# A change to a kernel

A Trainium2 kernel in raw Bass. Each change is traced through the code before it is run; then its result is given, and at the end why.

## The inputs

From the reference program:

~~~python
kernel_name = 'mk_lm_tower_d1_tok_ids4096_r4_e9ab71'
~~~

The reference program's inputs, by name, type and shape:

~~~text
x: int32 [16, 1024]
L0_tok_wte: float32 [1025, 64]
L0_tok_w1: float32 [1024, 64]
L0_tok_b1: float32 [64]
L0_tok_w2: float32 [64, 1024]
L0_tok_b2: float32 [1024]
L0_ffn_W: float32 [1024, 1024]
L0_ffn_bias: float32 [1024]
L0_ffn_A: float32 [16, 16, 1024]
L0_ffn_Bf: float32 [16, 1024, 16]
L0_ffn_coeffs: float32 [16]
L0_ffn_scales: float32 [16]
~~~

## The kernel

This version passes the check below. Parts that the changes do not touch are left out, as marked.

~~~python
import numpy as np
import concourse.bass as bass
from concourse import mybir
from concourse.alu_op_type import AluOpType as ALU
from contextlib import ExitStack
F32 = mybir.dt.float32
F32R = mybir.dt.float32r
I32 = mybir.dt.int32
U32 = mybir.dt.uint32
ACT = mybir.ActivationFunctionType
AX = mybir.AxisListType
P = 128
NSEQ, T, L = 16, 1024, 1024
E = 64
J = 16
VOCAB = 1024
NT = T // P
NE, R = 16, 16
ER = NE * R
KC = L // P
HALF = T // 2
EPS = 1e-5
GAP = 112.0
TOPK = 6
PAD = J
SPAN = PAD + T
XW = 32
NX = 8
def ge(eng, sem, count):
    if not isinstance(count, int) or count > 0:
        eng.wait_ge(sem, count)
def wait_alone(eng, sem, count, passed):
    eng.wait_ge(sem, count)
    if not isinstance(count, int):
        eng.sem_inc(passed, 1)
def tower_kernel(nc, ids, wte, w1, b1, w2, b2, wT, bias, aT, bfT, coeffs, scales,
                 ident, dft, idft, acf, lags, out, force_general=False):
    ctx = ExitStack()
    with ctx:
        def sb(name, shape, dt=F32):
            return ctx.enter_context(nc.sbuf_tensor(name, shape, dt))
        def ps(name, shape):
            return ctx.enter_context(nc.psum_tensor(name, shape, F32))
        def sem(name):
            return ctx.enter_context(nc.semaphore(name))
        xbar_twice = nc.dram_tensor("xbar_twice", (2 * L,), F32, kind="Internal").ap()
# ... lines 47 to 57 left out
        w_hi = sb("w_hi", [P, L], F32R)
        w_lo = sb("w_lo", [P, L], F32R)
# ... lines 60 to 72 left out
        u_hi = [sb(f"u_hi{p}", [P, T], F32R) for p in range(2)]
        u_lo = [sb(f"u_lo{p}", [P, T], F32R) for p in range(2)]
        xT = [sb(f"xT{p}", [P, NT // 2 * P], F32R) for p in range(2)]
        a_sb = [sb(f"a_sb{p}", [P, NT]) for p in range(2)]
        mean_sb = [sb(f"mean_sb{p}", [P, NT]) for p in range(2)]
# ... lines 78 to 96 left out
        obuf = sb("obuf", [P, 4, 2, L])
# ... lines 98 to 117 left out
        def hankel(c):
            tile = (P * c + 512) > L
            return lagged[tile][:, P * c - 512 * tile:P * c - 512 * tile + 512]
        g_hT = odd[:, 0:T]
        o_ps = ps("o_ps", [P, 4, 512])
# ... lines 123 to 126 left out
        def tiles_of(seq, odd_tiles):
            return seq.rearrange("p (j two n) -> p j two n", two=2, n=P)[:, :, odd_tiles, :]
        def pair_bank(bank, odd_tiles):
            return bank[E * odd_tiles:E * odd_tiles + E, :].rearrange("p (j n) -> p j n", n=P)
        def y_view(hh):
            return (mix_ps, sum_ps)[hh][:, 0:4 * (E + 3)].rearrange("p (j two n) -> p j two n", j=2, two=2)
        def in_pairs(rows):
            if len(rows.shape) == 2:
                return rows.rearrange("p (two j) -> p j two", two=2)
            return rows.rearrange("p (two j) n -> p j two n", two=2)
# ... lines 137 to 176 left out
        et_lo_kept = sem("et_lo_kept")
        et_top_kept = sem("et_top_kept")
        et_back_kept = sem("et_back_kept")
        conv_done = sem("conv_done")
        odd_kept = sem("odd_kept")
        shifts_added = sem("shifts_added")
        tanh_done = sem("tanh_done")
        h_done = sem("h_done")
        h_ready = sem("h_ready")
        h_saved = sem("h_saved")
        y_done = sem("y_done")
        prod_ready = sem("prod_ready")
        quad_ready = sem("quad_ready")
        var_ready = sem("var_ready")
        cert_step = sem("cert_step")
        scal_step = sem("scal_step")
        u_ready = sem("u_ready")
        x_step = sem("x_step")
        x_ready = sem("x_ready")
        h_hi_kept = sem("h_hi_kept")
        h_lo_kept = sem("h_lo_kept")
        ut_done = sem("ut_done")
        hi_kept = sem("hi_kept")
        lo_kept = sem("lo_kept")
        xt_done = sem("xt_done")
        xt_kept = sem("xt_kept")
        o_done = sem("o_done")
        oa_kept = sem("oa_kept")
        ov_kept = sem("ov_kept")
        stored = [sem(f"stored{q}") for q in range(4)]
        v_dve = sem("v_dve")
        v_pool = sem("v_pool")
        flag_set = sem("flag_set")
        g_pe, g_dve, g_act, g_pool = sem("g_pe"), sem("g_dve"), sem("g_act"), sem("g_pool")
        g_link = sem("g_link")
        pool_passed, sp_passed, dve_passed = (
            sem(f"{eng}_passed") for eng in ("pool", "sp", "dve"))
        g_table_in, g_stored = sem("g_table_in"), sem("g_stored")
        out_pairs = out.rearrange("s (q i p) o -> (s q) p i o", i=2, p=P)
        out_tiles = out.rearrange("s (i p) o -> (s i) p o", p=P)
        FIRST = 4
        def in_step(k, g, u):
            return isinstance(g, int) and 2 * g + u == k
        def steps(eng, step, after_step0, after_step1):
            for k in range(FIRST):
                step(k // 2, k % 2, True, k >= 1, k >= 2)
                if k == 0:
                    after_step0()
                if k == 1:
                    after_step1()
            with eng.Fori(FIRST // 2, NSEQ // 2) as g:
                step(g, 0, True, True, True)
                step(g, 1, True, True, True)
            for k in range(NSEQ, NSEQ + 2):
                step(k // 2, k % 2, False, k <= NSEQ, True)
        block = ctx.enter_context(nc.Block())
        @block.sync
        def _(sp):
            def load_wT(c):
                sp.dma_start(wT_sb[:, c:c + 2, :], wT[P * c:P * (c + 2), :].rearrange("(c p) n -> p c n", p=P)).then_inc(wT_in[c // 2], 16)
            def row_in(n, row):
                sp.dma_start(extra[n:n + 1, :].bitcast(F32), row.bitcast(F32)).then_inc(row0_in, 16)
# ... lines 239 to 253 left out
                width = L - P * n
                sp.dma_start(lagged[n][:, 0:width].bitcast(F32), bass.AP(xbar_twice.tensor, 512 * n + 1, [[1, P], [1, width]])).then_inc(hankel_in, 16)
            sp.wait_ge(base_hi_set, 2)
            sp.wait_ge(base_lo_set, 2)
            for n, row in ((0, b_hi), (1, b_lo), (5, bias_hi), (6, bias_lo), (7, bias_hi)):
                row_in(n, row)
            sp.wait_ge(g_hi_set, 2)
            for n in (2, 4):
                row_in(n, g_hi)
            sp.wait_ge(g_lo_set, 2)
            row_in(3, g_lo)
            sp.wait_ge(row0_in, 16 * NX)
            for i in range(1, 4):
                sp.dma_start(extra[XW * i:XW * i + NX, :].bitcast(F32), extra[0:NX, :].bitcast(F32)).then_inc(rows_in, 16)
            def step(g, u, front, mid, back):
                if back:
                    c = 2 * (g - 1) + u
                    last = not front and not mid
                    for q in range(3 if last else 4):
                        sp.wait_ge(oa_kept, NT * c + 2 * q + 2)
                        sp.wait_ge(ov_kept, NT * c + 2 * q + 2)
                        sp.dma_start(out_pairs[bass.ds(4 * c + q, 1)].rearrange("a p i o -> (a p) i o"),
                                     obuf[:, q, :, :]).then_inc(stored[q], 16)
                    if last:
                        sp.wait_ge(oa_kept, NT * c + 7)
                        sp.wait_ge(ov_kept, NT * c + 7)
                        sp.dma_start(out_tiles[NT * c + 6], obuf[:, 3, 0, :]).then_inc(stored[3], 16)
                        sp.wait_ge(oa_kept, NT * c + 8)
                        sp.dma_start(out_tiles[NT * c + 7][:, 0:512], obuf[:, 3, 1, 0:512]).then_inc(stored[3], 16)
                        sp.wait_ge(ov_kept, NT * c + 8)
                        sp.dma_start(out_tiles[NT * c + 7][:, 512:L], obuf[:, 3, 1, 512:L]).then_inc(stored[3], 16)
            steps(sp, step, lambda: None, lambda: None)
            for q in range(4):
                sp.wait_ge(stored[q], 16 * (NSEQ + 2 * (q == 3)))
            sp.wait_ge(flag_set, 1)
            need = sp.value_load(flag[0:1, 0:1], min_val=0, max_val=1)
            table = obuf[:, :, :, :].rearrange("p a b n -> p (a b) n")
            with sp.If(need != 0):
                with sp.Fori(0, NSEQ * NT) as t:
                    for n, (src, used, count) in enumerate((
                            (dft, g_dve, 10 * t + 1), (acf, g_pe, 11 * t + 4), (lags, g_pe, 11 * t + 5),
                            (dft, g_dve, 10 * t + 5), (idft, g_pe, 11 * t + 7), (wT, g_pe, 11 * t + 8))):
                        sp.wait_ge(used, count)
                        dst, rows = (table[:, 0, :], src) if n == 2 else (table, src.rearrange("(c p) n -> p c n", p=P))
                        sp.dma_start(dst, rows).then_inc(g_table_in, 16)
                        wait_alone(sp, g_table_in, 96 * t + 16 * n + 16, sp_passed)
                    sp.wait_ge(g_dve, 10 * t + 10)
                    sp.dma_start(out_tiles[bass.ds(t, 1)].rearrange("a p o -> (a p) o"), g_hT[:, :]).then_inc(g_stored, 16)
                    wait_alone(sp, g_stored, 16 * t + 16, sp_passed)
        @block.gpsimd
        def _(pool):
            def gather(s, p, uses):
                ge(pool, et_done, uses)
                pool.tensor_copy(idx_now[p][:, :], ids_sb[:, bass.ds(NT * s, NT)]).then_inc(idx_ready, 1)
                wait_alone(pool, idx_ready, s + 1, pool_passed)
            def gather_rows(p, i):
                pool.indirect_dma_start(
                    gathered[p][:, i, :], None, wte,
                    bass.IndirectOffsetOnAxis(ap=idx_now[p][:, i:i + 1].bitcast(U32), axis=0),
                ).then_inc(rows_gathered[p], 16)
            pool.memset(x_row[:, :, :, :].bitcast(F32), 0.0)
# ... lines 315 to 322 left out
            for i in range(NT):
                gather_rows(0, i)
            def step(g, u, front, mid, back, last=False):
                a, b = 2 * g + u, 2 * g + u - 1
                more = front and not last
                if in_step(1, g, u):
                    pool.wait_ge(half_set, 1)
                    pool.tensor_scalar(minus_half[:, :], minus_half[:, :], 1.0, -0.5, ALU.mult, ALU.add).then_inc(half_set, 1)
                if more:
                    gather(a + 1, 1 - u, a)
                    for i in range(3):
                        gather_rows(1 - u, i)
                if mid:
                    pb = 1 - u
                    wait_alone(pool, var_ready, b + 1, pool_passed)
                    pool.tensor_scalar(var_eps[:, :], var[:, :], 1.0, EPS, ALU.mult, ALU.add).then_inc(scal_step, 1)
                    wait_alone(pool, scal_step, 7 * b + 1, pool_passed)
                    if in_step(1, g, u):
                        pool.wait_ge(half_set, 2)
                    pool.tensor_tensor(inv_std[:, :], var_eps[:, :], minus_half[:, :], ALU.pow).then_inc(scal_step, 1)
                    wait_alone(pool, scal_step, 7 * b + 2, pool_passed)
                    pool.tensor_scalar(a_sb[pb][:, :], inv_std[:, :], 1.0, None, ALU.add).then_inc(scal_step, 1)
                    wait_alone(pool, scal_step, 7 * b + 3, pool_passed)
                    pool.tensor_tensor(a_sq[:, :], a_sb[pb][:, :], a_sb[pb][:, :], ALU.mult).then_inc(scal_step, 1)
                    wait_alone(pool, scal_step, 7 * b + 4, pool_passed)
                    pool.tensor_tensor(var2[:, :], a_sq[:, :], var[:, :], ALU.mult).then_inc(scal_step, 1)
                    wait_alone(pool, scal_step, 7 * b + 5, pool_passed)
                    pool.tensor_scalar(var2_eps[:, :], var2[:, :], 1.0, EPS, ALU.mult, ALU.add).then_inc(scal_step, 1)
                    wait_alone(pool, scal_step, 7 * b + 6, pool_passed)
                    pool.tensor_tensor(beta[:, :], var2_eps[:, :], minus_half[:, :], ALU.pow).then_inc(scal_step, 1)
# ... lines 353 to 378 left out
        def _(act):
# ... lines 380 to 383 left out
            act.dma_start(pad_col[:, :], wte[VOCAB:VOCAB + 1, :].rearrange("a e -> e a")).then_inc(pad_in, 16)
            act.dma_start(bias_row[:, :], bias).then_inc(bias_in, 16)
            act.dma_start(er_ld[:, 0:2], coeffs).then_inc(small_in, 16)
            act.dma_start(er_ld[:, 2:4], scales).then_inc(small_in, 16)
# ... lines 388 to 394 left out
            nc.scalar.copy(shift_hi[:, :, :], w1_ld).then_inc(shift_hi_set, 1)
            nc.scalar.copy(w_hi[0:E + 1, :], w2c[:, :]).then_inc(base_hi_set, 1)
            act.wait_ge(bias_in, 16)
            nc.scalar.copy(bias_hi, bias_row[:, :]).then_inc(base_hi_set, 1)
            act.wait_ge(pad_conv_done, 1)
            nc.scalar.copy(odd[0:E, 0:1], conv_ps[0:E, 0:1]).then_inc(pad_conv_kept, 1)
            def tile_out(c, pc, i):
                q = i // 2
                if i % 2 == 0:
                    ge(act, stored[q], 16 * c)
                act.wait_ge(o_done, NT * c + i + 1)
                nc.scalar.activation(obuf[:, q, i % 2, 0:512], o_ps[:, 2 * (i % 2), :], ACT.Identity,
                                     bias=mean_sb[pc][:, i:i + 1], scale=a_sb[pc][:, i:i + 1]).then_inc(oa_kept, 1)
            def step(g, u, front, mid, back):
                a, b, c = 2 * g + u, 2 * g + u - 1, 2 * (g - 1) + u
                pb = 1 - u
                def keep_et_hi():
                    act.wait_ge(et_done, a + 1)
                    for odd_tiles in range(2):
                        nc.scalar.copy(tiles_of(et_hl[u][0:E, PAD:SPAN], odd_tiles),
                                       pair_bank(et_ps, odd_tiles)).then_inc(et_hi_kept, 1)
                def keep_et_back():
                    act.wait_ge(et_hi_kept, 2 * a + 2)
                    nc.scalar.copy(et_hh[u][E:P, PAD + 8:PAD + 8 + T], et_hl[u][0:E, PAD:SPAN].bitcast(F32)).then_inc(et_back_kept, 1)
                def keep_odd(hh):
                    act.wait_ge(conv_done, 2 * a + hh + 1)
                    ge(act, shifts_added, 2 * a + hh)
                    n = HALF - hh
                    nc.scalar.copy(odd[0:E, HALF * hh + 1:HALF * hh + 1 + n], conv_ps[E:P, 0:n]).then_inc(odd_kept, 1)
                def take_tanh(hh):
                    act.wait_ge(shifts_added, 2 * a + hh + 1)
                    rows = slice(E * hh, E * (hh + 1))
                    nc.scalar.activation(hT[u][rows, 0:HALF], hT[u][rows, 0:HALF], ACT.Tanh,
                                         bias=b1_col[rows, 0:1]).then_inc(tanh_done, 1)
                def keep_h_hi(n):
                    act.wait_ge(tanh_done, 2 * b + 2)
                    dst, src = ((u_hi[pb][0:E, 0:HALF], hT[pb][0:E, 0:HALF]), (hT[pb][E:P, HALF:T].bitcast(F32R), hT[pb][E:P, 0:HALF]),
                                (u_hi[pb][0:E, HALF:T], hT[pb][E:P, 0:HALF]))[n]
                    nc.scalar.copy(dst, src).then_inc(h_hi_kept, 1)
                def keep_h_rows():
                    act.wait_ge(h_done, b + 1)
                    ge(act, h_saved, b)
                    nc.scalar.copy(in_pairs(h_row[:, :, 0:E]),
                                   sum_ps[:, :].rearrange("p (j two e) -> p j two e", two=2, e=E)).then_inc(h_ready, 1)
                if mid and not front:
                    keep_h_rows()
                if back:
                    tile_out(c, u, 0)
                if mid and front and not in_step(1, g, u):
                    keep_h_rows()
                if front:
# ... lines 446 to 459 left out
                if in_step(1, g, u):
                    act.wait_ge(row0_in, 16 * 5)
                    act.wait_ge(g_done, 1)
                    nc.scalar.copy(w_hi[E:P, :], o_ps[0:E, 0:2, :].rearrange("p a n -> p (a n)")).then_inc(g_hi_set, 1)
                    nc.scalar.copy(g_hi, o_ps[E:E + 1, 0:2, :].rearrange("p a n -> p (a n)")).then_inc(g_hi_set, 1)
                if front:
                    keep_odd(0)
                if mid and not front:
                    keep_h_hi(0)
                if back:
                    tile_out(c, u, 4)
                if front:
                    take_tanh(0)
                if mid and not front:
                    keep_h_hi(1)
                if back:
                    tile_out(c, u, 5)
                if mid and not front:
                    keep_h_hi(2)
                if back and not front and not mid:
                    tile_out(c, u, 6)
                if front and not in_step(1, g, u):
                    keep_odd(1)
                if mid:
                    act.wait_ge(ut_done, b + 1)
                    for odd_tiles in range(2):
                        nc.scalar.copy(tiles_of(u_hi[pb][E:P, :], odd_tiles), pair_bank(sum_ps, odd_tiles)).then_inc(hi_kept, 1)
                    act.wait_ge(xt_done, b + 1)
                    nc.scalar.copy(xT[pb][:, :], et_ps[:, :]).then_inc(xt_kept, 1)
                if in_step(1, g, u):
                    keep_odd(1)
                if front:
                    take_tanh(1)
                if back and (front or mid):
                    tile_out(c, u, 6)
                if back:
                    tile_out(c, u, 7)
            steps(act, step, lambda: None, lambda: None)
            act.wait_ge(flag_set, 1)
            need = act.value_load(flag[0:1, 0:1], min_val=0, max_val=1)
            with act.If(need != 0):
                with act.Fori(0, NSEQ * NT) as t:
                    act.wait_ge(g_pe, 11 * t + 1)
                    nc.scalar.copy(g_hT[0:E + 1, 0:P], mix_ps[0:E + 1, 0:P]).then_inc(g_act, 1)
                    act.wait_ge(g_pe, 11 * t + 3)
                    nc.scalar.copy(hT[1][:, :], o_ps[:, 2:4, :].rearrange("p a n -> p (a n)")).then_inc(g_act, 1)
                    act.wait_ge(g_pe, 11 * t + 4)
                    spec = gathered[0][:, :, :].rearrange("p i n -> p (i n)")
                    nc.scalar.copy(spec, o_ps[:, 0:2, :].rearrange("p a n -> p (a n)"))
                    nc.scalar.activation(gathered[1][:, :, :].rearrange("p i n -> p (i n)"),
                                         o_ps[:, 0:2, :].rearrange("p a n -> p (a n)"), ACT.Square).then_inc(g_act, 1)
                    act.wait_ge(g_dve, 10 * t + 4)
                    nc.scalar.activation(g_row[:, 16:16 + TOPK], g_row[:, 8:8 + TOPK], ACT.Exp, bias=g_row[:, 3:4],
                                         accum_out=g_row[:, 2:3]).then_inc(g_act, 1)
                    act.wait_ge(g_pe, 11 * t + 6)
                    nc.scalar.copy(hT[1][:, :], o_ps[:, 2:4, :].rearrange("p a n -> p (a n)")).then_inc(g_act, 1)
                    act.wait_ge(g_pe, 11 * t + 7)
                    nc.scalar.copy(gathered[1][:, :, :].rearrange("p i n -> p (i n)"),
                                   o_ps[:, 0:2, :].rearrange("p a n -> p (a n)")).then_inc(g_act, 1)
                    act.wait_ge(g_pe, 11 * t + 9)
                    nc.scalar.copy(hT[1][:, :], o_ps[:, 2:4, :].rearrange("p a n -> p (a n)")).then_inc(g_act, 1)
        @block.vector
        def _(dve):
            nc.vector.memset(hbar[E:E + 1, :], 1.0).then_inc(ones_set, 1)
            nc.vector.memset(moments_two[:, :], 0.0).then_inc(blocks_zeroed, 1)
# ... lines 525 to 559 left out
            nc.vector.tensor_reduce(odd_sum[:, :], w1_ld[0:E].rearrange("p (j two) n -> p two n j", two=2)[:, 1], AX.X,
                                    ALU.add).then_inc(odd_sum_set, 1)
            dve.wait_ge(mom_done, 4)
            dve.wait_ge(w2T_kept, 2)
            nc.vector.tensor_tensor(prod[:, :, :], w2cT, o_ps[:, 3, 0:E + 1].unsqueeze(1).to_broadcast([P, KC, E + 1]),
                                    ALU.mult).then_inc(xbar_step, 1)
            dve.wait_ge(xbar_step, 1)
            nc.vector.tensor_reduce(xbar_col[:, :], prod[:, :, :], AX.X, ALU.add).then_inc(mom_kept, 1)
            dve.wait_ge(mom_kept, 4)
            nc.vector.tensor_copy(xbar_col_r[:, :], xbar_col[:, :]).then_inc(xbar_step, 1)
            def tile_out(c, pc, i):
                q = i // 2
                if i % 2 == 0:
                    ge(dve, stored[q], 16 * c)
                dve.wait_ge(o_done, NT * c + i + 1)
                nc.vector.tensor_scalar(obuf[:, q, i % 2, 512:L], o_ps[:, 2 * (i % 2) + 1, :], a_sb[pc][:, i:i + 1],
                                        mean_sb[pc][:, i:i + 1], ALU.mult, ALU.add).then_inc(ov_kept, 1)
            def keep_xbar_rows():
                dve.wait_ge(mom_done, 5)
                nc.vector.tensor_copy(xbar_rows, o_ps[0:KC, 2, 2 * P:3 * P]).then_inc(mom_kept, 1)
            def keep_xa():
                dve.wait_ge(small_in, 32)
                nc.vector.tensor_tensor(er_w[:, :], er_ld[:, 0:2], er_ld[:, 2:4], ALU.mult).then_inc(xa_kept, 1)
                dve.wait_ge(xa_done, 1)
                nc.vector.tensor_copy(xa_sb, sum_ps[0:E + 1, 0:ER]).then_inc(xa_kept, 1)
            def least_gap():
                dve.wait_ge(acf_done, 1)
                nc.vector.reduce_max(verdict[0:1, 1:2], conv_ps[0:1, :], AX.X).then_inc(acf_kept, 1)
                dve.wait_ge(acf_kept, 1)
                nc.vector.scalar_tensor_tensor(verdict[0:1, 2:3], mix_ps[0:1, 3 * P:3 * P + 1], 1.0 - 1.0 / 512, verdict[0:1, 1:2],
                                               ALU.mult, ALU.subtract).then_inc(acf_kept, 1)
            def base_lo_halves():
                dve.wait_ge(base_hi_set, 2)
                nc.vector.tensor_tensor(w_lo[0:E + 1, :], w2c[:, :], w_hi[0:E + 1, :].bitcast(F32), ALU.subtract).then_inc(base_lo_set, 1)
                nc.vector.tensor_tensor(bias_lo, bias_row[:, :], bias_hi.bitcast(F32), ALU.subtract).then_inc(base_lo_set, 1)
            gw = o_ps[0:E, 0:2, :].rearrange("p a n -> p (a n)")
            gb = o_ps[E:E + 1, 0:2, :].rearrange("p a n -> p (a n)")
            def g_lo_halves():
                dve.wait_ge(row0_in, 16 * 5)
                dve.wait_ge(g_hi_set, 1)
                nc.vector.tensor_tensor(w_lo[E:P, :], gw, w_hi[E:P, :].bitcast(F32), ALU.subtract).then_inc(g_lo_set, 1)
                dve.wait_ge(g_hi_set, 2)
                nc.vector.tensor_tensor(g_lo, gb, g_hi.bitcast(F32), ALU.subtract).then_inc(g_lo_set, 1)
            def give_verdict():
                dve.wait_ge(v_pool, 1)
                nc.vector.scalar_tensor_tensor(verdict[0:1, 5:6], verdict[0:1, 0:1], 4.0 * L, verdict[0:1, 4:5], ALU.mult,
                                               ALU.add).then_inc(v_dve, 1)
                dve.wait_ge(v_dve, 2)
                nc.vector.tensor_scalar(verdict[0:1, 6:7], verdict[0:1, 2:3], 0.98, -2 * GAP * EPS, ALU.mult,
                                        ALU.add).then_inc(v_dve, 1)
                dve.wait_ge(v_dve, 3)
                nc.vector.tensor_tensor(verdict[0:1, 7:8], verdict[0:1, 5:6], verdict[0:1, 6:7], ALU.is_le).then_inc(v_dve, 1)
                dve.wait_ge(v_dve, 4)
                scale, shift = (0.0, 1.0) if force_general else (-1.0, 1.0)
                nc.vector.tensor_scalar(flag[:, :], verdict[0:1, 7:8], scale, shift, ALU.mult, ALU.add).then_inc(flag_set, 1)
            def step(g, u, front, mid, back):
                a, b, c = 2 * g + u, 2 * g + u - 1, 2 * (g - 1) + u
                pb = 1 - u
                if not front and not mid:
                    dve.wait_ge(cert_step, 3 * NSEQ)
                    nc.vector.reduce_max(verdict[:, 3:4], cert_max[:, :], AX.X).then_inc(v_dve, 1)
                def keep_et_lo():
                    for odd_tiles in range(2):
                        dve.wait_ge(et_hi_kept, 2 * a + odd_tiles + 1)
                        hi, lo = (tiles_of(et_hl[u][r:r + E, PAD:SPAN], odd_tiles) for r in (0, E))
                        nc.vector.tensor_tensor(lo, pair_bank(et_ps, odd_tiles), hi.bitcast(F32), ALU.subtract).then_inc(et_lo_kept, 1)
                def keep_et_top():
                    dve.wait_ge(et_hi_kept, 2 * a + 2)
                    nc.vector.tensor_copy(et_hh[u][0:E, PAD:SPAN], et_hl[u][0:E, PAD:SPAN].bitcast(F32)).then_inc(et_top_kept, 1)
                def add_shifts(hh):
                    dve.wait_ge(odd_kept, 2 * a + hh + 1)
                    cols = slice(HALF * hh, HALF * (hh + 1))
                    nc.vector.tensor_tensor(hT[u][E * hh:E * hh + E, 0:HALF], conv_ps[0:E, :], odd[0:E, cols],
                                            ALU.add).then_inc(shifts_added, 1)
                def variance(hh):
                    dve.wait_ge(h_ready, b + 1)
                    dve.wait_ge(y_done, 2 * b + hh + 1)
                    y, pairs = y_view(hh), slice(2 * hh, 2 * hh + 2)
                    products = prod[:, 4 * hh:4 * hh + 4, :].rearrange("p (j two) n -> p j two n", two=2)
                    nc.vector.tensor_tensor(products, y[:, :, :, 0:E + 1], in_pairs(h_row)[:, pairs], ALU.mult).then_inc(prod_ready, 1)
                    nc.vector.tensor_scalar(in_pairs(mean_sb[pb][:, :])[:, pairs], y[:, :, :, E + 1], last_moments[:, 1:2],
                                            None, ALU.add)
                    nc.vector.tensor_scalar(in_pairs(lin[:, :])[:, pairs], y[:, :, :, E + 2], last_moments[:, 2:3], None, ALU.add)
                    dve.wait_ge(prod_ready, 2 * b + hh + 1)
                    nc.vector.tensor_reduce(in_pairs(quad[:, :])[:, pairs], products, AX.X, ALU.add).then_inc(quad_ready, 1)
                def both(col):
                    return col[:, :].unsqueeze(2).to_broadcast([P, NT, 2])
                def scale_h():
                    dve.wait_ge(scal_step, 7 * b + 7)
                    nc.vector.tensor_tensor(bh_row, h_row[:, :, 0:E],
                                            beta[:, :].unsqueeze(2).to_broadcast([P, NT, E]), ALU.mult).then_inc(u_ready, 1)
                    nc.vector.reciprocal(inv_a[:, :], a_sb[pb][:, :]).then_inc(x_step, 1)
                    nc.vector.tensor_copy(x_row[:, :, :, 2:4], both(beta).unsqueeze(3).to_broadcast([P, NT, 2, 2])).then_inc(x_step, 1)
                    dve.wait_ge(x_step, 3 * b + 1)
# ... lines 654 to 671 left out
                if mid:
                    variance(1)
                    dve.wait_ge(quad_ready, 2 * b + 2)
                    nc.vector.tensor_scalar(var[:, :], quad[:, :], last_moments[:, 0:1], None, ALU.add).then_inc(var_ready, 1)
                if front and back:
                    keep_et_lo()
# ... lines 678 to 687 left out
                if mid:
# ... lines 689 to 691 left out
                    nc.vector.scalar_tensor_tensor(cert[:, :], lin[:, :], -8.0 * L, cert[:, :], ALU.mult,
                                                   ALU.add).then_inc(cert_step, 1)
                    dve.wait_ge(cert_step, 3 * b + 2)
                    nc.vector.tensor_tensor(cert_max[:, :], cert_max[:, :], cert[:, :], ALU.max).then_inc(cert_step, 1)
                def keep_h_lo(hh):
                    dve.wait_ge(h_hi_kept, 3 * b + 1 + hh)
                    if hh == 0:
                        nc.vector.tensor_tensor(u_lo[pb][0:E, 0:HALF], hT[pb][0:E, 0:HALF], u_hi[pb][0:E, 0:HALF].bitcast(F32),
                                                ALU.subtract).then_inc(h_lo_kept, 1)
                    else:
                        nc.vector.tensor_tensor(u_lo[pb][0:E, HALF:T], hT[pb][E:P, 0:HALF], hT[pb][E:P, HALF:T],
                                                ALU.subtract).then_inc(h_lo_kept, 1)
                if mid and front:
# ... lines 705 to 710 left out
                    add_shifts(0)
                if back:
                    tile_out(c, u, 4)
                if not front and not mid:
                    least_gap()
                    give_verdict()
                if mid and not front:
                    keep_h_lo(0)
                if back:
                    tile_out(c, u, 5)
                if mid and not front:
                    keep_h_lo(1)
                if mid and not in_step(1, g, u):
                    scale_h()
                if back and not front and not mid:
                    tile_out(c, u, 6)
                if front and not in_step(1, g, u):
                    add_shifts(1)
                if mid:
                    for odd_tiles in range(2):
                        dve.wait_ge(hi_kept, 2 * b + odd_tiles + 1)
                        nc.vector.tensor_tensor(tiles_of(u_lo[pb][E:P, :], odd_tiles), pair_bank(sum_ps, odd_tiles),
                                                tiles_of(u_hi[pb][E:P, :], odd_tiles).bitcast(F32), ALU.subtract).then_inc(lo_kept, 1)
                if in_step(1, g, u):
                    add_shifts(1)
                if back and (front or mid):
                    tile_out(c, u, 6)
                if back:
                    tile_out(c, u, 7)
            def after_step0():
                dve.wait_ge(xa_kept, 1)
                dve.wait_ge(xa_done, 2)
                for n in range(2):
                    nc.vector.tensor_scalar(xaT_sb[:, n, :], mix_ps[:, (E + 1) * n:(E + 1) * (n + 1)], er_w[:, n:n + 1],
                                            None, ALU.mult).then_inc(xa_kept, 1)
            steps(dve, step, after_step0, lambda: None)
            dve.wait_ge(flag_set, 1)
            need = dve.value_load(flag[0:1, 0:1], min_val=0, max_val=1)
            with dve.If(need != 0):
                ab0, ab1 = hT[0][:, :], hT[1][:, :]
                rows = u_rows[:, 0:L]
                spec_x, spec_w = (gathered[n][:, :, :].rearrange("p i n -> p (i n)") for n in range(2))
                left, right = (o_ps[:, n:n + 2, :].rearrange("p a n -> p (a n)") for n in (0, 2))
                lag_row = obuf[:, 0, 0, :]
                LINKS = 26
                with dve.Fori(0, NSEQ * NT) as t:
                    count = [0]
                    def link(ins):
                        count[0] += 1
                        ins.then_inc(g_link, 1)
                        wait_alone(dve, g_link, LINKS * t + count[0], dve_passed)
                    def variance_eps(src, col):
                        for n in range(2):
                            last = nc.vector.bn_stats(g_stats[:, 6 * n:6 * n + 6], src[:, 512 * n:512 * (n + 1)])
                        link(last)
                        link(nc.vector.bn_aggr(g_mv[:, :], g_stats[:, :]))
                        nc.vector.tensor_scalar(g_row[:, col:col + 1], g_mv[:, 1:2], EPS, None, ALU.add).then_inc(g_dve, 1)
                    link(nc.vector.tensor_copy(prod[:, 0, 0:E], h_all[:, bass.ds(E * t, E)]))
                    nc.vector.memset(prod[:, 0, E:E + 1], 1.0).then_inc(g_dve, 1)
                    dve.wait_ge(g_pe, 11 * t + 2)
                    variance_eps(left, 0)
                    link(nc.vector.tensor_copy(g_row[:, 6:7], sum_ps[:, 0:1]))
                    link(nc.vector.tensor_scalar(rows, left, g_row[:, 6:7], None, ALU.add))
                    dve.wait_ge(g_pool, 2 * t + 1)
                    nc.vector.tensor_scalar(ab0, left, g_mv[:, 0:1], g_row[:, 1:2], ALU.subtract, ALU.mult).then_inc(g_dve, 1)
# ... lines 776 to 787 left out
                    for n in range(1, TOPK):
                        link(nc.vector.tensor_scalar(left, lag_row, g_row[:, 24 + n:25 + n], g_row[:, 16 + n:17 + n],
                                                     ALU.is_equal, ALU.mult))
                        add = nc.vector.tensor_tensor(ab0, ab0, left, ALU.add)
                        if n < TOPK - 1:
                            link(add)
                    add.then_inc(g_dve, 1)
                    dve.wait_ge(g_act, 7 * t + 6)
                    h_ = L // 2
# ... lines 797 to 800 left out
                    link(nc.vector.tensor_tensor(left[:, h_:L], xc, ws, ALU.mult))
                    nc.vector.tensor_tensor(ab0[:, 0:h_], ab0[:, 0:h_], left[:, 0:h_], ALU.add)
                    link(nc.vector.tensor_tensor(ab0[:, h_:L], ab0[:, h_:L], left[:, h_:L], ALU.subtract))
                    nc.vector.tensor_tensor(ab0[0:1, 0:P], xc[0:1, 0:P], wc[0:1, 0:P], ALU.mult)
# ... lines 805 to 815 left out
                    dve.wait_ge(g_pe, 11 * t + 11)
                    nc.vector.tensor_tensor(g_hT[:, :], rows, left, ALU.add).then_inc(g_dve, 1)
                    dve.wait_ge(g_stored, 16 * t + 16)
                    assert count[0] == LINKS, count
        @block.tensor
        def _(pe):
# ... lines 822 to 828 left out
            def weight_product(c, halves):
                if c % 2 == 0:
                    pe.wait_ge(wT_in[c // 2], 16)
                for n in halves:
                    mm(o_ps[0:E + 1, n, :], w2cT[:, c, :], wT_sb[:, c, 512 * n:512 * (n + 1)], start=(c == 0), stop=False)
            def xa_product(first, end):
                pe.wait_ge(aT_in, 16)
                for c in range(first, end):
                    last = mm(sum_ps[0:E + 1, 0:ER], w2cT[:, c, :], aT_sb[:, c, :], start=(c == 0), stop=(c == KC - 1))
                return last
# ... lines 839 to 845 left out
            pe.wait_ge(ones_set, 1)
            mm(o_ps[0:E + 1, 3, P:P + 1], moments[:, 0:E + 1], hbar[:, 0:1], start=True, stop=True).then_inc(mom_done, 1)
            weight_product(0, (1,))
            pe.wait_ge(mom_kept, 2)
            mm(o_ps[:, 2, P:P + 1], hbar[:, :], moments[:, E + 2:E + 3], start=True, stop=True)
            mm(o_ps[:, 2, P + 1:P + 4], hbar[E:E + 1, :], moments[E:E + 1, E:E + 3], start=True, stop=True).then_inc(mom_done, 1)
            tr(o_ps[:, 3, 0:E + 1], hbar[:, :], ident_sb[0:E + 1, 0:E + 1]).then_inc(mom_done, 1)
            xa_product(0, KC // 2)
            pe.wait_ge(odd_sum_set, 1)
            pe.wait_ge(pad_in, 16)
            mm(conv_ps[0:E, 0:1], odd_sum[:, :], pad_col[:, :], start=True, stop=True).then_inc(pad_conv_done, 1)
            def xbar_by_rows():
                pe.wait_ge(mom_kept, 4)
                tr(o_ps[0:KC, 2, 2 * P:3 * P], xbar_col[:, :], ident_sb[:, :]).then_inc(mom_done, 1)
            def xa_by_columns():
                pe.wait_ge(xa_kept, 2)
                for n in range(2):
                    last = tr(mix_ps[:, (E + 1) * n:(E + 1) * (n + 1)], xa_sb[:, P * n:P * (n + 1)], ident_sb[0:E + 1, 0:E + 1])
                last.then_inc(xa_done, 1)
            def low_rank_products():
                pe.wait_ge(bfT_in, 16)
                for e in range(2):
                    for n in range(2):
                        last = mm(o_ps[0:E + 1, n, :], xaT_sb[:, e, :], bfT_sb[:, e, 512 * n:512 * (n + 1)], start=False, stop=(e == 1))
                last.then_inc(g_done, 1)
            def xbar_correlation():
                pe.wait_ge(hankel_in, 32)
                pe.wait_ge(xbar_step, 2)
                pe.wait_ge(shifts_added, 2 * NSEQ)
                for c in range(KC):
                    mm(conv_ps[0:1, :], xbar_col_r[:, c:c + 1], hankel(c), start=(c == 0), stop=(c == KC - 1))
                for c in range(KC):
                    last = mm(mix_ps[0:1, 3 * P:3 * P + 1], xbar_col[:, c:c + 1], xbar_col[:, c:c + 1], start=(c == 0), stop=(c == KC - 1))
                last.then_inc(acf_done, 1)
            def step(g, u, front, mid, back):
                a, b, c = 2 * g + u, 2 * g + u - 1, 2 * (g - 1) + u
                pb = 1 - u
                def main_products(i):
                    cols = slice(P * i, P * (i + 1))
                    factors = ((u_hi[u][:, cols], w_hi), (u_lo[u][:, cols], w_hi), (u_hi[u][:, cols], w_lo))
                    for n in range(2):
                        for f, (lhsT, rhs) in enumerate(factors):
                            last = mm(o_ps[:, 2 * (i % 2) + n, :], lhsT, rhs[:, 512 * n:512 * (n + 1)],
                                      start=(i % 2 == 0 and f == 0), stop=(i % 2 == 1 and f == len(factors) - 1))
                    return last
                def even_tile(q):
                    if q == 0:
                        pe.wait_ge(h_hi_kept, 3 * c + 3)
                        pe.wait_ge(h_lo_kept, 2 * c + 2)
                        pe.wait_ge(hi_kept, 2 * c + 2)
                        pe.wait_ge(lo_kept, 2 * c + 2)
                        pe.wait_ge(xt_kept, c + 1)
                    ge(pe, oa_kept, NT * c + 2 * q - 1)
                    ge(pe, ov_kept, NT * c + 2 * q - 1)
                    main_products(2 * q)
                def four_rank_terms(q):
                    if q == 0 and in_step(2, g, u):
                        pe.wait_ge(rows_in, 48)
                    ge(pe, oa_kept, NT * c + 2 * q)
                    ge(pe, ov_kept, NT * c + 2 * q)
                    for k in range(4):
                        rows = slice(XW * k, XW * k + NX)
                        ins = mm(o_ps[:, k, :], xT[u][rows, P * q:P * (q + 1)], extra[rows, 512 * (k % 2):512 * (k % 2 + 1)],
                                 start=(k >= 2), stop=(k < 2))
                        if k == 1:
                            ins.then_inc(o_done, 1)
                def odd_tile(q):
                    main_products(2 * q + 1).then_inc(o_done, 1)
                def transpose_scaled():
                    pe.wait_ge(u_ready, b + 1)
                    for j in range(NT // 2):
                        last = tr(sum_ps[:, P * j:P * (j + 1)], bh_row[:, 2 * j:2 * j + 2, :].rearrange("p i e -> p (i e)"),
                                  ident_sb[:, :])
                    last.then_inc(ut_done, 1)
                    pe.wait_ge(x_ready, b + 1)
                    ge(pe, et_lo_kept, 2 * (a + front))
                    for q in range(NT // 2):
                        last = tr(et_ps[:, P * q:P * (q + 1)],
                                  x_row[:, 2 * q:2 * q + 2, :, :].bitcast(F32).rearrange("p i d x -> p (i d x)"), ident_sb[:, :])
                    last.then_inc(xt_done, 1)
                def transpose_rows():
                    pe.wait_ge(rows_gathered[u], 16 * NT * (g + 1))
                    ge(pe, et_lo_kept, 2 * a)
                    ge(pe, xt_kept, a - 1)
                    for j in range(NT // 2):
                        last = tr(et_ps[:, P * j:P * (j + 1)],
                                  gathered[u][:, 2 * j:2 * j + 2, :].rearrange("p i e -> p (i e)"), ident_sb[:, :])
                    last.then_inc(et_done, 1)
                def transpose_h():
                    ge(pe, hi_kept, 2 * b)
                    ge(pe, lo_kept, 2 * b)
                    pe.wait_ge(tanh_done, 2 * b + 2)
                    for j in range(NT // 2):
                        last = tr(sum_ps[:, P * j:P * (j + 1)], hT[pb][:, P * j:P * (j + 1)], ident_sb[:, :])
                    last.then_inc(h_done, 1)
                def moments_of(hh):
                    if hh == 0 and in_step(1, g, u):
                        pe.wait_ge(xa_kept, 4)
                    if hh == 1:
                        pe.wait_ge(h_ready, b + 1)
                    bank, width = (mix_ps, sum_ps)[hh], 2 * (E + 3)
                    for n in range(2):
                        col = P * (2 * hh + n)
                        last = mm(bank[:, width * n:width * (n + 1)], hT[pb][:, col:col + P], moments_two[:, :], start=True, stop=True)
                    last.then_inc(y_done, 1)
                def conv_half(hh):
# ... lines 952 to 959 left out
                    for m in range(J // 2):
                        mm(conv_ps[:, :], shift_hi[:, 2 * m:2 * m + 2, :], et_hl[u][:, col - 2 * m:col - 2 * m + HALF],
                           start=(m == 0), stop=False)
                    if hh == 0:
                        pe.wait_ge(et_top_kept, a + 1)
                        pe.wait_ge(et_back_kept, a + 1)
                    for m in range(J // 4):
                        last = mm(conv_ps[:, :], shift_lo[:, 2 * m:2 * m + 2, :], et_hh[u][:, col - 2 * m:col - 2 * m + HALF],
                                  start=False, stop=(m == J // 4 - 1))
                    last.then_inc(conv_done, 1)
                if in_step(0, g, u):
# ... lines 971 to 980 left out
                if in_step(1, g, u):
# ... lines 982 to 992 left out
                    return
                if mid and not front:
                    transpose_h()
                    moments_of(0)
# ... lines 997 to 1017 left out
                    moments_of(0)
                if front:
                    transpose_rows()
                if back:
                    odd_tile(0)
                if mid:
                    moments_of(1)
                if back:
                    even_tile(1)
                    four_rank_terms(1)
                    odd_tile(1)
                if front:
                    conv_half(0)
                if back:
                    even_tile(2)
                    four_rank_terms(2)
                    odd_tile(2)
                if back and not front:
                    even_tile(3)
                    four_rank_terms(3)
                if front:
                    conv_half(1)
                if mid:
                    transpose_scaled()
                if back and front:
                    even_tile(3)
                    four_rank_terms(3)
                if back:
                    odd_tile(3)
            def after_step1():
                pe.wait_ge(g_hi_set, 2)
                pe.wait_ge(g_lo_set, 2)
            pe.wait_ge(blocks_set, 2)
            steps(pe, step, lambda: None, after_step1)
            pe.wait_ge(flag_set, 1)
            need = pe.value_load(flag[0:1, 0:1], min_val=0, max_val=1)
            with pe.If(need != 0):
                ab0, ab1 = hT[0][:, :], hT[1][:, :]
                spec_w = gathered[1][:, :, :].rearrange("p i n -> p (i n)")
                left, right = (o_ps[:, n:n + 2, :].rearrange("p a n -> p (a n)") for n in (0, 2))
                table = obuf[:, :, :, :].rearrange("p a b n -> p (a b) n")
                def transpose_all():
                    for c in range(KC):
                        last = tr(right[:, P * c:P * (c + 1)], ab0[:, P * c:P * (c + 1)], ident_sb[:, :])
                    last.then_inc(g_pe, 1)
                def spectrum():
                    for m in range(KC):
                        for c in range(KC):
                            last = mm(left[:, P * m:P * (m + 1)], table[:, c, P * m:P * (m + 1)], ab1[:, P * c:P * (c + 1)],
                                      start=(c == 0), stop=(c == KC - 1))
                    last.then_inc(g_pe, 1)
                def rows_from(dst, lhsT):
                    for n in range(2):
                        for c in range(KC):
                            last = mm(dst[:, 512 * n:512 * (n + 1)], lhsT[:, P * c:P * (c + 1)], table[:, c, 512 * n:512 * (n + 1)],
                                      start=(c == 0), stop=(c == KC - 1))
                    last.then_inc(g_pe, 1)
                with pe.Fori(0, NSEQ * NT) as t:
                    pe.wait_ge(g_dve, 10 * t + 1)
                    tr(mix_ps[0:E + 1, 0:P], prod[:, 0, :], ident_sb[:, :]).then_inc(g_pe, 1)
                    pe.wait_ge(g_act, 7 * t + 1)
                    for n in range(2):
                        mm(left[:, 512 * n:512 * (n + 1)], g_hT[0:E + 1, 0:P], w2c[:, 512 * n:512 * (n + 1)], start=True, stop=True)
                    mm(sum_ps[:, 0:1], g_hT[0:E + 1, 0:P], w2mean[:, :], start=True, stop=True).then_inc(g_pe, 1)
                    pe.wait_ge(g_dve, 10 * t + 3)
                    transpose_all()
# ... lines 1084 to 1100 left out
                    for e in range(2):
                        for c in range(KC):
                            last = mm(sum_ps[:, P * e:P * (e + 1)], aT_sb[:, c, P * e:P * (e + 1)], ab1[:, P * c:P * (c + 1)],
                                      start=(c == 0), stop=(c == KC - 1))
                    last.then_inc(g_pe, 1)
# ... lines 1106 to 1115 left out
def kernel(**inputs):
# ... lines 1117 to 1129 left out
    arrays = {
# ... lines 1131 to 1141 left out
        "lags": np.tile(np.arange(L, dtype=np.float32), (P, 1)),
# ... lines 1143 to 1145 left out
    args = {n: nc.dram_tensor(f"in_{n}", v.shape, mybir.dt.from_np(v.dtype), kind="ExternalInput").ap()
            for n, v in arrays.items()}
    out = nc.dram_tensor("out", (NSEQ, T, L), F32, kind="ExternalOutput").ap()
# ... lines 1149 to 1152 left out
~~~

## The check

Each version is built for the chip and then run in the instruction-level simulator with its race detector on. The run must end, and the outputs must be finite and agree with the reference within bounds. A version can fail by a data race, a semaphore race, a deadlock, NaN or inf, wrong values, a read of memory that it has not written, or a refusal by the build. The simulator fills memory that was never written with NaN and refuses most reads of bytes that still belong to an earlier tile.

## Change 1, to the kernel above

~~~diff
--- before.py
+++ after.py
@@ -201,6 +201,8 @@
         xt_done = sem("xt_done")
         xt_kept = sem("xt_kept")
         o_done = sem("o_done")
+        last_half_done = sem("last_half_done")
+        last_kept = sem("last_kept")
         oa_kept = sem("oa_kept")
         ov_kept = sem("ov_kept")
         stored = [sem(f"stored{q}") for q in range(4)]
@@ -278,13 +280,11 @@
                         sp.wait_ge(oa_kept, NT * c + 7)
                         sp.wait_ge(ov_kept, NT * c + 7)
                         sp.dma_start(out_tiles[NT * c + 6], obuf[:, 3, 0, :]).then_inc(stored[3], 16)
-                        sp.wait_ge(oa_kept, NT * c + 8)
-                        sp.dma_start(out_tiles[NT * c + 7][:, 0:512], obuf[:, 3, 1, 0:512]).then_inc(stored[3], 16)
                         sp.wait_ge(ov_kept, NT * c + 8)
-                        sp.dma_start(out_tiles[NT * c + 7][:, 512:L], obuf[:, 3, 1, 512:L]).then_inc(stored[3], 16)
+                        sp.dma_start(out_tiles[NT * c + 7][:, 512:768], obuf[:, 3, 1, 512:768]).then_inc(stored[3], 16)
             steps(sp, step, lambda: None, lambda: None)
             for q in range(4):
-                sp.wait_ge(stored[q], 16 * (NSEQ + 2 * (q == 3)))
+                sp.wait_ge(stored[q], 16 * (NSEQ + 3 * (q == 3)))
             sp.wait_ge(flag_set, 1)
             need = sp.value_load(flag[0:1, 0:1], min_val=0, max_val=1)
             table = obuf[:, :, :, :].rearrange("p a b n -> p (a b) n")
@@ -492,8 +492,19 @@
                     take_tanh(1)
                 if back and (front or mid):
                     tile_out(c, u, 6)
-                if back:
+                if back and (front or mid):
                     tile_out(c, u, 7)
+                if back and not front and not mid:
+                    act.wait_ge(last_half_done, 1)
+                    nc.scalar.activation(obuf[:, 3, 1, 0:512], o_ps[:, 2, :], ACT.Identity, bias=mean_sb[u][:, 7:8],
+                                         scale=a_sb[u][:, 7:8]).then_inc(last_kept, 1)
+                    act.wait_ge(last_kept, 1)
+                    act.dma_start(out_tiles[NT * c + 7][:, 0:512], obuf[:, 3, 1, 0:512]).then_inc(stored[3], 16)
+                    act.wait_ge(o_done, NT * c + 8)
+                    nc.scalar.activation(obuf[:, 3, 1, 768:L], o_ps[:, 3, 256:512], ACT.Identity, bias=mean_sb[u][:, 7:8],
+                                         scale=a_sb[u][:, 7:8]).then_inc(last_kept, 1)
+                    act.wait_ge(last_kept, 2)
+                    act.dma_start(out_tiles[NT * c + 7][:, 768:L], obuf[:, 3, 1, 768:L]).then_inc(stored[3], 16)
             steps(act, step, lambda: None, lambda: None)
             act.wait_ge(flag_set, 1)
             need = act.value_load(flag[0:1, 0:1], min_val=0, max_val=1)
@@ -735,8 +746,12 @@
                     add_shifts(1)
                 if back and (front or mid):
                     tile_out(c, u, 6)
-                if back:
+                if back and (front or mid):
                     tile_out(c, u, 7)
+                if back and not front and not mid:
+                    dve.wait_ge(o_done, NT * c + 8)
+                    nc.vector.tensor_scalar(obuf[:, 3, 1, 512:768], o_ps[:, 3, 0:256], a_sb[u][:, 7:8], mean_sb[u][:, 7:8],
+                                            ALU.mult, ALU.add).then_inc(ov_kept, 1)
             def after_step0():
                 dve.wait_ge(xa_kept, 1)
                 dve.wait_ge(xa_done, 2)
@@ -909,6 +924,11 @@
                                  start=(k >= 2), stop=(k < 2))
                         if k == 1:
                             ins.then_inc(o_done, 1)
+                def last_tile():
+                    for n in range(2):
+                        for f, (lhsT, rhs) in enumerate(((u_hi[u], w_hi), (u_lo[u], w_hi), (u_hi[u], w_lo))):
+                            last = mm(o_ps[:, 2 + n, :], lhsT[:, 7 * P:T], rhs[:, 512 * n:512 * (n + 1)], start=False, stop=(f == 2))
+                        last.then_inc((last_half_done, o_done)[n], 1)
                 def odd_tile(q):
                     main_products(2 * q + 1).then_inc(o_done, 1)
                 def transpose_scaled():
@@ -1042,7 +1062,9 @@
                 if back and front:
                     even_tile(3)
                     four_rank_terms(3)
-                if back:
+                if back and not front and not mid:
+                    last_tile()
+                elif back:
                     odd_tile(3)
             def after_step1():
                 pe.wait_ge(g_hi_set, 2)
~~~

### Trace

1. The diff, hunk by hunk.
 - Two semaphores are added: `last_half_done` and `last_kept`.
 - SP: tile 7 of the last sequence is stored by SP only for columns 512:768. The `oa_kept` wait for `NT * c + 8` goes, and the final `stored[3]` count becomes `16 * (NSEQ + 3)`.
 - ACT: in the last step `tile_out(c, u, 7)` is replaced by two activations (o_ps bank 2 in full, then bank 3 columns 256:512) and two ACT-issued DMAs on `stored[3]`.
 - DVE: in the last step `tile_out(c, u, 7)` is replaced by one `tensor_scalar` over o_ps bank 3 columns 0:256 into obuf 512:768.
 - PE: `last_tile` is added, with columns `7 * P:T`, banks 2 and 3, and one increment per bank.
 - PE: the last step calls `last_tile()`, all other back steps `odd_tile(3)`.

2. Which step is affected? `steps` ends with k = 16 and 17. k = 16 gives g = 8, u = 0, mid = True. k = 17 gives g = 8, u = 1, front = mid = False, back = True, so c = 2*7+1 = 15. All four engines use conditions that hold at k = 17 only. In SP, `last = not front and not mid` is the same condition. k = 2..16 keep the old path.

3. PE at k = 17. `even_tile(3)` writes banks 0 and 1, and `four_rank_terms(3)` waits for `oa_kept` and `ov_kept` at 126. It then closes banks 0 and 1 (o_done 127) and opens banks 2 and 3 with `start=(k >= 2)`. Does `last_tile` keep the group? The old `main_products(7)` had start False and stop at f = 2, with the same three factors and banks `2 + n`. `lhsT[:, 7 * P:T]` is 896:1024, the old `cols`. The operands and the order are identical. Bank 2's third product raises `last_half_done` to 1, and bank 3's raises `o_done` to 128. The increments sit on the matmuls themselves, which the Trainium skill (PSUM page) requires for a completion signal. The accumulation is unchanged.

4. Do removed increments starve a wait? `oa_kept` now ends at 127. The remaining waits are SP at 122, 124, 126 and 127, and PE at most 126. The wait for 128 was removed with its producer. `ov_kept` still reaches 128 through the new DVE instruction, and SP waits for 128. No printed wait is stranded.

5. `stored[3]` total. c = 0..14 give 15 DMAs. The last step gives tile 6, columns 512:768, columns 0:512 and columns 768:L, which is 4. The sum is 19, or 304, and `16 * (16 + 3)` = 304. The sum matches.

6. Can the ACT DMA disturb an earlier wait on `stored[3]`? DVE waits for 240 in `tile_out(15, ., 6)`, and no line orders that wait before ACT's first DMA. However, ACT passed its own wait for 240 in its tile 6 before issuing, so all 15 earlier stores had completed and 240 was reached without the new increment. DVE cannot be released early. A like case exists in `row0_in`: DVE waits for 80, while SP adds further increments after `g_hi_set`, which ACT raises only after 80. The wait is sound.

7. obuf hazards. ACT writes obuf[:, 3, 1, 0:512] and 768:1024, and DVE writes 512:768, so the ranges are disjoint. The store of c = 14 read all of them; ACT and DVE both waited for `stored[3]` at 240 in tile 6. SP's tile 6 DMA reads obuf[:, 3, 0, :] only. ACT columns 768:L were formerly DVE's; the previous DVE write there precedes the c = 14 store, which ACT has observed. Each ACT DMA follows a wait on `last_kept` (1, then 2), so the write has landed. The four DRAM ranges cover rows of tile 127 once: 0:512, 512:768, 768:1024. The data is complete.

8. Scale and bias. `a_sb[u][:, 7:8]` and `mean_sb[u][:, 7:8]` with u = 1 match the old `pc = u`, and ACT and DVE have already read these tiles' buffers for tiles 0 to 6 of c = 15. Both are fp32 [P, 1] operands, legal for ACT and DVE. The last writer was sequence 15 at k = 16; k = 17 has no mid.

9. Bank 2. ACT reads `o_ps[:, 2, :]` after `last_half_done` 1 while PE writes bank 3. `o_ps` is [P, 4, 512] fp32, so each second index is 2 KiB, one bank. PE writes bank 2 no more in this step. DVE may then be at tile 6, which reads bank 1. The banks differ, and this overlap is clean.

10. Bank 3. ACT waits `act.wait_ge(o_done, NT * c + 8)` and reads `o_ps[:, 3, 256:512]`. DVE waits `dve.wait_ge(o_done, NT * c + 8)` and reads `o_ps[:, 3, 0:256]`. Does anything place one before the other? ACT's other waits in the new code before that read are `last_half_done` 1, which PE raises, and `last_kept` 1, which ACT raises itself. DVE has no wait on ACT: `last_kept` is not read by DVE, and `ov_kept` 128 is read only by SP. Both are released by the same increment, `o_done` = 128. Both cover all 128 partitions, hence all four quadrants of one bank.

11. Does disjointness of columns help? The PSUM page of the Trainium skill states that any two different engines on one bank and quadrant at once collide, ScalarE read with VectorE read included and disjoint columns included, and that the readers mostly get wrong data. The columns therefore give no protection.

12. Does timing separate them? ACT's bank 2 activation starts at `last_half_done`, while PE still has three 512-column products for bank 3. ACT may be held by that activation and the DMA issue, but this orders nothing, and 256-column reads starting from one event easily overlap.

13. Did earlier code share a bank this way? Old `tile_out` gave ACT bank `2 * (i % 2)` and DVE bank `2 * (i % 2) + 1`. `g_lo_halves` after `g_hi_set` 1 reads partitions 0:64, while ACT's second copy reads partition 64, another quadrant. `keep_et_lo` and the `hi_kept` loop also stay on the other partition half. Bank 3 in the last step is the first printed case of both engines in one bank and quadrant unordered.

14. Weighing. Counts, accumulation, buffer reuse and store coverage close. The one fault is the unordered ACT and DVE read of bank 3 after `o_done` 128, a PSUM bank conflict. The remaining doubt is whether the detector reports a pair of reads; if it does not, no other fault stands. The forecast is a failure as a data race of the bank-conflict kind.

Verdict before the run: it fails with a data race (chance of passing: 30 in 100).

### Result

The version failed with a data race.

~~~text
PsumBankConflict: PSUM bank conflict (core 0): Activation READ(o_ps) and the earlier DVE READ(o_ps) both use PSUM bank 3, partitions 0-31, and nothing orders them: the earlier instruction is DVE instruction #602 and engine Activation is only synchronized with DVE instructions through #600.
Prior Instruction I-1847 : DVE TensorScalarPtr wait:S[o_done]>=128 out=[dt.float32@obuf_set+7680:[[8192, 128], [1, 256]]] in=[dt.float32@o_ps_set+1536:[[2048, 128], [1, 256]], dt.float32@a_sb1_set+7:[[8, 128], [1, 1]], dt.float32@mean_sb1_set+7:[[8, 128], [1, 1]]] op0=AluOpType.mult reverse0=False op1=AluOpType.add reverse1=False apply_transpose=False is_tensor_scalar_addr=False is_scalar_tensor_tensor=False is_tensor_tensor_scan=False negate_second_output=False  update:S[ov_kept]++1
Current Instruction I-1199 : ACT Activation wait:S[o_done]>=128 out=[dt.float32@obuf_set+7936:[[8192, 128], [1, 256]]] in=[dt.float32@o_ps_set+1792:[[2048, 128], [1, 256]], dt.float32@mean_sb1_set+7:[[8, 128], [1, 1]], dt.float32@a_sb1_set+7:[[8, 128], [1, 1]], 0] func=ActivationFunctionType.Identity  update:S[last_kept]++1
~~~

## Trying a fix

Step 10 found this fault. I-1199 is ACT's activation from `o_ps[:, 3, 256:512]`, I-1847 (DVE #602) the `tensor_scalar` from columns 0:256; both wait only for `o_done` 128. An edge between them repairs it; DVE's existing `ov_kept` 128 supplies it.

~~~diff
--- before.py
+++ after.py
@@ -502,4 +502,5 @@
                     act.dma_start(out_tiles[NT * c + 7][:, 0:512], obuf[:, 3, 1, 0:512]).then_inc(stored[3], 16)
                     act.wait_ge(o_done, NT * c + 8)
+                    act.wait_ge(ov_kept, NT * c + 8)
                     nc.scalar.activation(obuf[:, 3, 1, 768:L], o_ps[:, 3, 256:512], ACT.Identity, bias=mean_sb[u][:, 7:8],
                                          scale=a_sb[u][:, 7:8]).then_inc(last_kept, 1)
~~~

The 128th increment of `ov_kept` sits on DVE's bank 3 read, so ACT reads that bank only afterwards. DVE waits for nothing that ACT does later, and no further `ov_kept` increment follows, so neither a deadlock nor a raced wait arises there. The remaining risk is a semaphore race on `stored[3]` that the bank conflict hid; ACT's own wait for 240 before its stores should order their increments. The total stays 304. A pass is likely. Chance of passing: 90 in 100.

The patched version passed the check.

The run confirms that one wait on `ov_kept` closes the conflict and that no `stored[3]` race lay behind it; the patched version was not run on a chip. The patch cures the fault. It keeps the column split but gives up the overlap of the two bank 3 reads. No other printed place needs mending.

## Why change 1 failed

The rule comes from the message and from the Trainium skill's PSUM page: two engines may not use one bank and quadrant at once, two reads of disjoint columns included. Before the change, `tile_out` gave ACT bank `2 * (i % 2)` and DVE the next one, so the two never met in tile 7. On a chip the stored values of tile 7 could be wrong, since an overlap is likely after a common release (not run).

The trace in hindsight. The trace's forecast was right. Steps 10 and 11 decided it. One count in step 7 is false: it speaks of four DRAM ranges for tile 127, but there are three, as its own list shows; the fourth DMA of step 5 stores tile 6 of the sequence. The coverage it concludes still holds. In the patched version the counts stand as before: `oa_kept` ends at 127, `ov_kept` at 128, and `stored[3]` at 16 * 19 = 304. DVE's wait for 240 is safe, as step 6 holds: ACT's stores are ordered after the increments that the wait counts. The doubt in step 14, whether the detector reports two reads, is settled: it does. "First printed case" in step 13 covers printed lines only.

To carry over. When the evacuation of a PSUM tile is split between ScalarE and VectorE, check that each bank and 32-partition quadrant is read by one engine, or that a semaphore orders the two reads; a column split inside one bank is not enough.
